# A change to a kernel

A Trainium2 kernel in Tile for eight cores. Each change is traced through the code before it is run; then its result is given, and at the end why.

## The inputs

From the reference program:

~~~python
kernel_name = 'mk_adj_ffn_d1_adj_r2_12a894'
_drawn_inputs = setup_float32
def setup_float32(seed: int=0):
    np.random.seed(seed)
    _w = jnp.asarray
    def _rec_inputs():
        import jax
        import jax.numpy as jnp
        _gk = jax.random.key(0)
        x = -0.0005207 + 1.001 * jax.random.normal(jax.random.fold_in(_gk, 1), (4096, 128), jnp.float32)
        _a = jax.random.bernoulli(jax.random.fold_in(_gk, 2), 0.00195312, (4096, 4096))
        _af = _a.astype(jnp.float32)
        adj = _af
        return (x, adj)
    x, adj = _rec_inputs()
    def _L0_gnn_setup():
        import jax, jax.numpy as jnp
        import numpy as np
        N, M, D = (4096, 4096, 128)
        GAMMA = 0.1
        NEG = -9000000000000000.0
        XAVIER_GAIN = 1.414
        key = jax.random.key(0)
        k1, k2, k3, k4, k5 = jax.random.split(key, 5)
        input1 = jax.random.normal(k1, (N, D), dtype=jnp.float32)
        input2 = jax.random.normal(k2, (M, D), dtype=jnp.float32)
        adj = (jax.random.uniform(k3, (N, M)) < 0.004).astype(jnp.float32)
        std = XAVIER_GAIN * float(np.sqrt(2.0 / (D + 1)))
        a1 = jax.random.normal(k4, (D, 1), dtype=jnp.float32) * std
        a2 = jax.random.normal(k5, (D, 1), dtype=jnp.float32) * std
        return {'input1': input1, 'input2': input2, 'adj': adj, 'a1': a1, 'a2': a2}
    _L0_gnn_all = _L0_gnn_setup()
    _L0_gnn_in = {k: v for k, v in _L0_gnn_all.items() if k in ('input2', 'a1', 'a2')}
    del _L0_gnn_all
    def _L0_ffn_setup():
        import jax, jax.numpy as jnp
        import numpy as np
        IN_CH = 128
        OUT_CH = 128
        key = jax.random.key(0)
        kx, kw, kb = jax.random.split(key, 3)
        x = jax.random.normal(kx, (8, 2048, IN_CH), dtype=jnp.float32)
        bound = 1.0 / np.sqrt(IN_CH)
        weight = jax.random.uniform(kw, (OUT_CH, IN_CH), dtype=jnp.float32, minval=-bound, maxval=bound)
        bias = jax.random.uniform(kb, (OUT_CH,), dtype=jnp.float32, minval=-bound, maxval=bound)
        return {'x': x, 'weight': weight, 'bias': bias}
    _L0_ffn_all = _L0_ffn_setup()
    _L0_ffn_in = {k: v for k, v in _L0_ffn_all.items() if k in ('weight', 'bias')}
    del _L0_ffn_all
    return {'x': x, 'adj': adj, 'L0_gnn_input2': _L0_gnn_in['input2'], 'L0_gnn_a1': _L0_gnn_in['a1'], 'L0_gnn_a2': _L0_gnn_in['a2'], 'L0_ffn_weight': _L0_ffn_in['weight'], 'L0_ffn_bias': _L0_ffn_in['bias']}
def setup_float32(seed=0):
    import zlib
    import numpy as np
    out = dict(_drawn_inputs(seed))
    spreads = {}
    factors = {'L0_ffn_bias': 3.466}
    for name, (base, spread) in spreads.items():
        noise = np.random.default_rng([zlib.crc32(name.encode()), seed]).standard_normal(out[name].shape)
        drawn = base * np.exp(spread * noise) if base else spread * noise
        out[name] = jnp.asarray(drawn.astype(out[name].dtype))
    for name, factor in factors.items():
        out[name] = (out[name] * factor).astype(out[name].dtype)
    return out
def setup_inputs():
    return {k: jnp.asarray(v).astype(jnp.bfloat16) for k, v in setup_float32(0).items()}
~~~

## The kernel

This version passes the check below.

~~~python
import math
import concourse.bass as bass
import concourse.tile as tile
from concourse import mybir
from concourse.masks import make_identity
BF = mybir.dt.bfloat16
F32 = mybir.dt.float32
I32 = mybir.dt.int32
ALU = mybir.AluOpType
ACT = mybir.ActivationFunctionType
AX = mybir.AxisListType
ET = mybir.EngineType
PSUM = bass.MemoryType.PSUM
N_IT = 4
N_JT = 32
LOG_SCALE = 72.0 * math.log(2.0)
LN_EPS = 1e-5
T_LIMIT = 20.0
RHO_LIMIT = 2.0 ** 25
NEG_BIG = -3.0e38
DEN_TINY = 2.0 ** -110
SETS = (range(0, 6), range(6, 11), range(11, 16), range(16, 21), range(21, 26), range(26, 32))
D1, P, A, D2, D3, D4 = SETS
CUT = 11
def input_shard_spec():
    return {
        "x": (("core_a", "core_b", "hbm"), None),
        "adj": (("core_a", "core_b", "hbm"), None),
    }
def kernel(tc, ins, outs):
    nc = tc.nc
    x, adj, vin = ins["x"], ins["adj"], ins["L0_gnn_input2"]
    a1, a2, wf, bias = ins["L0_gnn_a1"], ins["L0_gnn_a2"], ins["L0_ffn_weight"], ins["L0_ffn_bias"]
    out = outs[0]
    with (
        tc.tile_pool(name="const", bufs=1) as cp,
        tc.tile_pool(name="big", bufs=1) as bp,
        tc.tile_pool(name="work", bufs=2) as wp,
        tc.tile_pool(name="dram", bufs=1, space=bass.MemoryType.DRAM) as dp,
        tc.tile_pool(name="tp", bufs=2, space=PSUM) as tpp,
        tc.tile_pool(name="acc", bufs=1, space=PSUM) as accp,
        tc.tile_pool(name="misc", bufs=1, space=PSUM) as mp,
        tc.manual_schedule(engines={ET.PE, ET.DVE, ET.Activation, ET.SP, ET.Pool}),
    ):
        nc.scalar.preload_act_table_set("natural_log_exp_and_others")
        xs = cp.tile([128, N_IT, 128], BF, name="xs")
        nc.sync.dma_start(out=xs[:], in_=x[:, :].rearrange("(t p) d -> p t d", p=128))
        a1s = cp.tile([128, 1], BF, name="a1s")
        a2s = cp.tile([128, 1], BF, name="a2s")
        nc.scalar.dma_start(out=a1s[:], in_=a1[:, :])
        nc.scalar.dma_start(out=a2s[:], in_=a2[:, :])
        ws = cp.tile([128, 128], BF, name="ws")
        nc.scalar.dma_start(out=ws[:], in_=wf[:, :])
        bs = cp.tile([1, 128], BF, name="bs")
        nc.scalar.dma_start(out=bs[:], in_=bias[:].rearrange("(a d) -> a d", a=1))
        vT = [bp.tile([128, 1, 2048], BF, name=f"vT{h}") for h in range(2)]
        for h in range(2):
            nc.sync.dma_start_transpose(out=vT[h][:], in_=vin[h * 2048:(h + 1) * 2048, :])
        PIECES = {it: (((0, N_JT),) if it == 2 else ((0, CUT), (CUT, N_JT))) for it in range(N_IT)}
        aTt = {}
        for it in range(N_IT):
            for lo, hi in PIECES[it]:
                aTt[it, lo] = bp.tile([128, hi - lo, 128], BF, name=f"aT{it}_{lo}")
                nc.sync.dma_start_transpose(out=aTt[it, lo][:], in_=adj[it * 128:(it + 1) * 128, lo * 128:hi * 128])
        def aT(it, lo, hi):
            for a, b in PIECES[it]:
                if a <= lo and hi <= b:
                    return aTt[it, a][:, lo - a:hi - a, :]
        warm = cp.tile([128, 128], BF, name="warm")
        nc.vector.memset(warm[:], 1.0)
        ones = cp.tile([128, 512], BF, name="ones")
        nc.vector.memset(ones[:], 1.0)
        nls = cp.tile([128, 1], F32, name="nls")
        nc.vector.memset(nls[:], -LOG_SCALE)
        epsc = cp.tile([128, 1], F32, name="epsc")
        nc.vector.memset(epsc[:], LN_EPS)
        tiny = cp.tile([128, 1], F32, name="tiny")
        nc.vector.memset(tiny[:], 1e-30)
        tinyd = cp.tile([128, 1], F32, name="tinyd")
        nc.vector.memset(tinyd[:], DEN_TINY * 2.0 ** 40)
        ident = cp.tile([128, 128], BF, name="ident")
        make_identity(nc, ident[:])
        identf = cp.tile([128, 128], F32, name="identf")
        make_identity(nc, identf[:])
        va = []
        for g in range(4):
            vg = bp.tile([128, 8, 130], BF, name=f"va{g}")
            nc.gpsimd.memset(vg[:, :, 128:130], 1.0)
            va.append(vg)
        wm = accp.tile([128, 512], F32, name="wm", tag="acc2")
        for _ in range(42):
            nc.tensor.matmul(wm[:, 0:128], lhsT=warm[:], rhs=warm[:], start=True, stop=True)
        ea = cp.tile([128, N_JT], F32, name="ea")
        eb = cp.tile([128, N_JT], F32, name="eb")
        t_all = cp.tile([128, N_JT], F32, name="t_all")
        t2 = cp.tile([128, N_JT], F32, name="t2")
        tps = mp.tile([128, N_JT], F32, name="tps", tag="m")
        tvs, accs = {}, {}
        def v_cols(jt):
            return vT[jt // 16][:, 0, (jt % 16) * 128:(jt % 16) * 128 + 128]
        def v_dot(g):
            for jt in range(g * 8, g * 8 + 8):
                nc.tensor.matmul(tps[:, jt:jt + 1], lhsT=v_cols(jt), rhs=a2s[:],
                                 start=(jt == 0), stop=(jt % 8 == 7), skip_group_check=True)
        def v_back(g):
            tvs[g] = tpp.tile([128, 1024], BF, name="tv", tag="tp")
            for b in range(8):
                nc.tensor.transpose(tvs[g][:, b * 128:(b + 1) * 128], v_cols(g * 8 + b), ident[:])
        def v_aug(g):
            nc.scalar.activation(va[g][:, :, 0:128], tvs[g][:].rearrange("p (b d) -> p b d", b=8), ACT.Copy)
        def v_exp(h):
            hs = slice(h * 16, (h + 1) * 16)
            nc.scalar.activation(ea[:, hs], tps[:, hs], ACT.Exp, bias=nls[:])
            nc.scalar.activation(eb[:, hs], tps[:, hs], ACT.Exp, bias=nls[:], scale=0.2)
        def product(it, jts, lhs, reg, first, last):
            if it not in accs:
                accs[it] = accp.tile([128, 512], F32, name=f"acc{it}", tag=f"acc{it}")
            for jt in jts:
                nc.tensor.matmul(accs[it][:, reg * 256:reg * 256 + 129], lhsT=lhs(jt),
                                 rhs=va[jt // 8][:, jt % 8, 0:129],
                                 start=(first and jt == 0), stop=(last and jt == N_JT - 1), skip_group_check=True)
        LO, HI = range(0, CUT), range(CUT, N_JT)
        def agg(it, jts=range(N_JT)):
            product(it, jts, lambda jt: aT(it, jt, jt + 1)[:, 0, :], 0, True, True)
        a1r = cp.tile([128, 128], BF, name="a1r")
        a1f = cp.tile([128, 1], F32, name="a1f")
        st = cp.tile([128, N_IT, 6], F32, name="st")
        mv = cp.tile([128, N_IT, 2], F32, name="mv")
        rs = cp.tile([128, N_IT], F32, name="rs")
        xn = cp.tile([128, N_IT, 128], BF, name="xn")
        xT = cp.tile([128, 512], BF, name="xT")
        rho = cp.tile([128, 512], BF, name="rho")
        chk = cp.tile([128, 2], F32, name="chk")
        xmb = cp.tile([128, N_IT, 128], F32, name="xmb")
        x0 = cp.tile([128, N_IT, 128], F32, name="x0")
        us = [bp.tile([128, len(r), 512], BF, name=f"u{r[0]}") for r in SETS]
        def u(jt):
            for r, t in zip(SETS, us):
                if jt in r:
                    return t[:, jt - r[0], :]
        def upper(eng, jts):
            for jt in jts:
                eng.tensor_scalar(out=u(jt), in0=rho[:], scalar1=ea[:, jt:jt + 1], scalar2=eb[:, jt:jt + 1],
                                  op0=ALU.mult, op1=ALU.max)
        def upper_act(jts):
            lrs = [wp.tile([128, 512], F32, name="lr", bufs=4) for _ in jts]
            for jt, lr in zip(jts, lrs):
                nc.scalar.activation(lr[:], sp[:], ACT.Relu, bias=t_all[:, jt:jt + 1])
            for jt, lr in zip(jts, lrs):
                nc.scalar.activation(u(jt), lr[:], ACT.Exp, scale=0.8, bias=t2[:, jt:jt + 1])
        for t in range(N_IT):
            nc.vector.bn_stats(out=st[:, t, :], in_=xs[:, t, :])
        for t in range(N_IT):
            nc.vector.bn_aggr(out=mv[:, t, :], in_=st[:, t, :])
        nc.scalar.activation(rs[:], mv[:, :, 1], ACT.Ln, bias=epsc[:])
        nc.scalar.activation(rs[:], rs[:], ACT.Exp, scale=-0.5)
        wst = cp.tile([128, 1], F32, name="wst")
        wc = cp.tile([128, 128], BF, name="wc")
        nc.scalar.activation(wc[:], ws[:], ACT.Copy, scale=1.0 / 128.0, accum_out=wst[:])
        nc.gpsimd.tensor_scalar(out=wc[:], in0=ws[:], scalar1=wst[:], scalar2=None, op0=ALU.subtract)
        nc.vector.tensor_copy(out=a1f[:], in_=a1s[:])
        nc.vector.tensor_scalar(out=a1r[:], in0=ones[:, 0:128], scalar1=a1f[:], scalar2=None, op0=ALU.mult)
        for t in range(N_IT):
            nc.vector.tensor_scalar(out=xn[:, t, :], in0=xs[:, t, :], scalar1=mv[:, t, 0:1], scalar2=rs[:, t:t + 1],
                                    op0=ALU.subtract, op1=ALU.mult)
        def center(its):
            for it in its:
                nc.vector.tensor_scalar(out=x0[:, it, :], in0=xs[:, it, :], scalar1=mv[:, it, 0:1], scalar2=None,
                                        op0=ALU.subtract)
        misc = accp.tile([128, 512], F32, name="misc", tag="acc3")
        bb = cp.tile([128, 128], F32, name="bb")
        wT = cp.tile([128, 128], BF, name="wT")
        nc.tensor.matmul(misc[:, 128:256], lhsT=ones[0:1, 0:128], rhs=bs[:], start=True, stop=True)
        v_back(0)
        tx = tpp.tile([128, 1024], BF, name="tx", tag="tp")
        for t in range(N_IT):
            nc.tensor.transpose(tx[:, t * 128:(t + 1) * 128], xn[:, t, :], ident[:])
        nc.vector.tensor_copy(out=xT[:], in_=tx[:, 0:512])
        v_dot(0)
        v_dot(1)
        sp = mp.tile([128, 512], F32, name="sp", tag="sp")
        nc.tensor.matmul(sp[:], lhsT=a1r[:], rhs=xT[:], start=True, stop=True)
        nc.scalar.activation(bb[:], misc[:, 128:256], ACT.Copy)
        v_aug(0)
        v_exp(0)
        center(range(0, 2))
        for it in range(N_IT):
            nc.vector.tensor_scalar(out=xmb[:, it, :], in0=bb[:], scalar1=mv[:, it, 0:1], scalar2=None, op0=ALU.add)
        nc.scalar.activation(rho[:], sp[:], ACT.Exp, scale=0.8, accum_out=chk[:, 0:1])
        v_dot(2)
        v_dot(3)
        v_back(1)
        v_back(2)
        okc = cp.tile([128, 2], BF, name="okc")
        flag = cp.tile([1, 1], I32, name="flag")
        upper(nc.vector, range(0, 1))
        nc.vector.tensor_reduce(out=chk[:, 1:2], in_=tps[:], axis=AX.X, op=ALU.max, apply_absolute_value=True)
        upper(nc.vector, range(1, 2))
        nc.vector.tensor_scalar(out=okc[:, 0:1], in0=chk[:, 1:2], scalar1=T_LIMIT, scalar2=None, op0=ALU.is_le)
        nc.vector.scalar_tensor_tensor(out=okc[:, 1:2], in0=chk[:, 0:1], scalar=RHO_LIMIT, in1=okc[:, 0:1],
                                       op0=ALU.is_le, op1=ALU.mult)
        nc.tensor.matmul(misc[0:1, 0:1], lhsT=okc[:, 1:2], rhs=ones[:, 0:1], start=True, stop=True)
        v_exp(1)
        nc.scalar.activation(t_all[:], tps[:], ACT.Copy)
        v_aug(1)
        agg(0, LO[:8])
        upper(nc.gpsimd, P)
        upper(nc.vector, range(2, 3))
        nc.vector.tensor_scalar(out=flag[:], in0=misc[0:1, 0:1], scalar1=127.5, scalar2=None, op0=ALU.is_lt)
        nc.vector.tensor_scalar(out=t2[:], in0=t_all[:], scalar1=0.2, scalar2=-LOG_SCALE, op0=ALU.mult, op1=ALU.add)
        upper(nc.vector, D1[3:])
        v_back(3)
        agg(0, LO[8:])
        tw = tpp.tile([128, 1024], BF, name="tw", tag="tp")
        nc.tensor.transpose(tw[:, 0:128], wc[:], ident[:])
        v_aug(2)
        v_aug(3)
        upper_act(A[:2])
        nc.scalar.activation(wT[:], tw[:, 0:128], ACT.Copy)
        upper_act(A[2:])
        unsafe = nc.values_load(flag[0:1, 0:1], engines=[ET.DVE, ET.SP, ET.Activation], min_val=0, max_val=1)
        with tc.If(unsafe > 0):
            t_dram = dp.tile([4096], F32, name="t_dram")
            m_dram = dp.tile([512], F32, name="m_dram")
            with tc.tile_pool(name="slow", bufs=1) as fp:
                nc.sync.dma_start(out=t_dram[:].rearrange("(c p) -> p c", p=128), in_=t_all[:])
                s_bc = fp.tile([128, 512], F32, name="s_bc")
                nc.scalar.activation(s_bc[:], sp[:], ACT.Copy)
                t_bc = fp.tile([128, 1024], F32, name="t_bc")
                rows = fp.tile([128, 1024], BF, name="rows")
                pen = fp.tile([128, 1024], F32, name="pen")
                mt = fp.tile([128, N_IT, 4], F32, name="mt")
                for g in range(4):
                    gs = slice(g * 1024, (g + 1) * 1024)
                    nc.sync.dma_start(out=t_bc[:], in_=t_dram[gs].rearrange("(a n) -> a n", a=1).broadcast_to([128, 1024]))
                    for it in range(N_IT):
                        nc.sync.dma_start(out=rows[:], in_=adj[it * 128:(it + 1) * 128, gs])
                        nc.vector.tensor_scalar(out=pen[:], in0=rows[:], scalar1=0.0, scalar2=NEG_BIG,
                                                op0=ALU.is_le, op1=ALU.mult)
                        nc.vector.tensor_tensor(out=pen[:], in0=pen[:], in1=t_bc[:], op=ALU.add)
                        nc.vector.tensor_reduce(out=mt[:, it, g:g + 1], in_=pen[:], axis=AX.X, op=ALU.max)
                mt2 = fp.tile([128, N_IT], F32, name="mt2")
                nc.vector.tensor_reduce(out=mt2[:], in_=mt[:], axis=AX.X, op=ALU.max)
                nc.sync.dma_start(out=m_dram[:].rearrange("(t p) -> p t", p=128), in_=mt2[:])
                m = fp.tile([128, 512], F32, name="m")
                nc.sync.dma_start(out=m[:], in_=m_dram[:].rearrange("(a n) -> a n", a=1).broadcast_to([128, 512]))
                nc.vector.tensor_tensor(out=m[:], in0=m[:], in1=s_bc[:], op=ALU.add)
                nc.vector.scalar_tensor_tensor(out=m[:], in0=m[:], scalar=0.2, in1=m[:], op0=ALU.mult, op1=ALU.max)
                for jt in range(N_JT):
                    z = fp.tile([128, 512], F32, name="z")
                    nc.vector.tensor_scalar(out=z[:], in0=s_bc[:], scalar1=t_all[:, jt:jt + 1], scalar2=None, op0=ALU.add)
                    nc.vector.scalar_tensor_tensor(out=z[:], in0=z[:], scalar=0.2, in1=z[:], op0=ALU.mult, op1=ALU.max)
                    nc.vector.tensor_tensor(out=z[:], in0=z[:], in1=m[:], op=ALU.subtract)
                    nc.vector.tensor_scalar(out=z[:], in0=z[:], scalar1=0.0, scalar2=-200.0, op0=ALU.min, op1=ALU.max)
                    nc.scalar.activation(z[:], z[:], ACT.Exp, bias=nls[:])
                    nc.vector.tensor_copy(out=u(jt), in_=z[:])
        ys, qs = {}, {}
        def epi_y(it):
            qs[it] = wp.tile([128, 2], F32, name="q", bufs=4)
            ys[it] = wp.tile([128, 128], F32, name="y", bufs=4)
            nc.scalar.activation(ys[it][:], accs[it][:, 0:128], ACT.Copy, scale=0.9)
            last = it == N_IT - 1
            nc.scalar.activation(qs[it][:, 0:1], accs[it][:, 128:129], ACT.Ln, scale=0.1 * (1.0 if last else 2.0 ** 40),
                                 bias=tiny[:])
            if last:
                nc.scalar.activation(qs[it][:, 0:1], qs[it][:, 0:1], ACT.Exp, scale=-1.0)
        def epi_yx(it):
            nc.gpsimd.tensor_tensor(out=ys[it][:], in0=ys[it][:], in1=x0[:, it, :], op=ALU.add)
        mine = bp.tile([128, N_IT, 128], BF, name="mine")
        every = bp.tile([128, N_IT, 1024], BF, name="every")
        w = [bp.tile([128, N_JT, 128], BF, name=f"w{it}") for it in range(N_IT)]
        def weights(it, lo, hi):
            for r, t in zip(SETS, us):
                if lo in r:
                    nc.vector.tensor_tensor(out=w[it][:, lo:hi, :], in0=aT(it, lo, hi),
                                            in1=t[:, lo - r[0]:hi - r[0], it * 128:(it + 1) * 128], op=ALU.min)
        def att(it, jts):
            product(it, jts, lambda jt: w[it][:, jt, :], 1, False, True)
        N_ALT = 2
        zs, rss, svs, zTs = {}, {}, {}, {}
        incs = []
        def epi_c(it):
            q, den = qs[it], accs[it][:, 384:385]
            if it < N_IT - 1:
                nc.scalar.activation(q[:, 1:2], den, ACT.Ln, bias=tinyd[:], scale=2.0 ** 40)
                nc.scalar.activation(q[:, 1:2], q[:, 1:2], ACT.Exp, scale=-1.0, bias=q[:, 0:1])
            else:
                nc.vector.tensor_scalar(out=q[:, 1:2], in0=den, scalar1=DEN_TINY, scalar2=q[:, 0:1],
                                        op0=ALU.max, op1=ALU.mult)
                nc.vector.reciprocal(out=q[:, 1:2], in_=q[:, 1:2])
        def epi_z(it):
            z = zs[it] = wp.tile([128, 128], F32, name="z", bufs=4)
            if it < N_ALT:
                cn = wp.tile([128, 128], F32, name="cn")
                nc.scalar.activation(cn[:], accs[it][:, 256:384], ACT.Copy, scale=qs[it][:, 1:2])
                nc.gpsimd.tensor_tensor(out=z[:], in0=cn[:], in1=ys[it][:], op=ALU.add)
            else:
                nc.vector.scalar_tensor_tensor(out=z[:], in0=accs[it][:, 256:384], scalar=qs[it][:, 1:2],
                                               in1=ys[it][:], op0=ALU.mult, op1=ALU.add)
            nc.gpsimd.tensor_tensor(out=xmb[:, it, :], in0=z[:], in1=xmb[:, it, :], op=ALU.add)
        def epi_bn(it):
            svs[it] = wp.tile([128, 8], F32, name="sv", bufs=4)
            nc.vector.bn_stats(out=svs[it][:, 0:6], in_=zs[it][:])
        def epi_ag(it):
            nc.vector.bn_aggr(out=svs[it][:, 6:8], in_=svs[it][:, 0:6])
        def epi_t(it):
            t = tpp.tile([128, 512], F32, name="zT", tag="tp")
            nc.tensor.transpose(t[:, 0:128], zs[it][:], identf[:])
            zTs[it] = wp.tile([128, 128], BF, name="zTs", bufs=4)
            if it < N_IT - 1:
                nc.scalar.activation(zTs[it][:], t[:, 0:128], ACT.Copy)
            else:
                nc.vector.tensor_copy(out=zTs[it][:], in_=t[:, 0:128])
        def epi_r(it):
            r = rss[it] = wp.tile([128, 1], F32, name="rr", bufs=4)
            nc.scalar.activation(r[:], svs[it][:, 7:8], ACT.Ln, bias=epsc[:])
            nc.scalar.activation(r[:], r[:], ACT.Exp, scale=-0.5)
        def epi_f(it):
            nc.tensor.matmul(accs[it][:, 0:128], lhsT=zTs[it][:], rhs=wT[:], start=True, stop=True)
        def wts(it, r):
            weights(it, r[0], r[-1] + 1)
        def step(it, r):
            wts(it, r)
            att(it, r)
        def upper_safe(r):
            with tc.If(unsafe == 0):
                upper(nc.vector, r)
        step(0, D1)
        agg(0, HI)
        upper_safe(D2)
        step(0, D2)
        agg(1, LO)
        step(1, D1)
        upper_safe(D3)
        agg(1, HI)
        step(0, D3)
        step(1, D2)
        step(1, D3)
        upper_safe(D4[:3])
        step(0, A)
        step(1, A)
        step(0, P)
        step(1, P)
        epi_y(0)
        epi_yx(0)
        epi_y(1)
        epi_yx(1)
        upper_safe(D4[3:])
        center(range(2, N_IT))
        agg(2)
        epi_y(2)
        epi_yx(2)
        step(0, D4)
        epi_c(0)
        epi_z(0)
        step(1, D4)
        epi_c(1)
        epi_z(1)
        step(2, D1)
        step(2, P)
        step(2, A)
        step(2, D2)
        agg(3, LO)
        agg(3, HI)
        wts(2, D3)
        wts(2, D4)
        epi_bn(0)
        epi_ag(0)
        epi_bn(1)
        epi_ag(1)
        epi_r(0)
        epi_r(1)
        epi_y(3)
        epi_t(0)
        epi_t(1)
        att(2, D3)
        att(2, D4)
        epi_f(0)
        epi_f(1)
        with tc.collective(replica_groups=[list(range(8))], shared_outs=[every[:]], sems=N_IT) as cc:
            def epi_o(it):
                nc.vector.scalar_tensor_tensor(out=mine[:, it, :], in0=accs[it][:, 0:128], scalar=rss[it][:],
                                               in1=xmb[:, it, :], op0=ALU.mult, op1=ALU.add)
                incs.append(cc.remote_dma_broadcast_einops(every[:, it], mine[:, it], remote_sem=cc.sems[it],
                                                           repeat="R (a b) f -> S (R a) (b f)", sizes={"a": 16, "b": 8}))
            step(3, D1)
            step(3, P)
            step(3, A)
            step(3, D2)
            step(3, D3)
            epi_o(0)
            epi_o(1)
            epi_c(2)
            epi_yx(3)
            wts(3, D4)
            epi_z(2)
            epi_bn(2)
            epi_ag(2)
            epi_t(2)
            epi_r(2)
            att(3, D4)
            epi_f(2)
            epi_c(3)
            epi_z(3)
            epi_bn(3)
            epi_o(2)
            epi_ag(3)
            epi_r(3)
            epi_t(3)
            epi_f(3)
            epi_o(3)
            for it in range(N_IT):
                cc.wait_inc(cc.sems[it], incs[it], acquire=[every[:, it]])
                nc.sync.dma_start(out=out[:, :].rearrange("(r t a b) d -> t r a (b d)", r=8, a=16, b=8)[it],
                                  in_=every[:, it])
~~~

## The check

Each version is built for the chip and then run in the instruction-level simulator with its race detector on. The run must end, and the outputs must be finite and agree with the reference within bounds. A version can fail by a data race, a semaphore race, a deadlock, NaN or inf, wrong values, a read of memory that it has not written, or a refusal by the build. The simulator fills memory that was never written with NaN and refuses most reads of bytes that still belong to an earlier tile. Tile gives a tile its slot at its first write; tiles of one tag take their slots in the order in which the code first writes them, while other ready work may be reordered; a deadlock over slots is found when the kernel is built.

## Change 1, to the kernel above

~~~diff
--- before.py
+++ after.py
@@ -102,12 +102,17 @@
             for jt in range(g * 8, g * 8 + 8):
                 nc.tensor.matmul(tps[:, jt:jt + 1], lhsT=v_cols(jt), rhs=a2s[:],
                                  start=(jt == 0), stop=(jt % 8 == 7), skip_group_check=True)
-        def v_back(g):
-            tvs[g] = tpp.tile([128, 1024], BF, name="tv", tag="tp")
-            for b in range(8):
+        def v_back(g, bs=range(8)):
+            if g not in tvs:
+                tvs[g] = tpp.tile([128, 1024], BF, name="tv", tag="tp")
+            for b in bs:
                 nc.tensor.transpose(tvs[g][:, b * 128:(b + 1) * 128], v_cols(g * 8 + b), ident[:])
-        def v_aug(g):
-            nc.scalar.activation(va[g][:, :, 0:128], tvs[g][:].rearrange("p (b d) -> p b d", b=8), ACT.Copy)
+        def v_aug(g, eng=None):
+            src = tvs[g][:].rearrange("p (b d) -> p b d", b=8)
+            if eng is None:
+                nc.scalar.activation(va[g][:, :, 0:128], src, ACT.Copy)
+            else:
+                eng.tensor_copy(out=va[g][:, :, 0:128], in_=src)
         def v_exp(h):
             hs = slice(h * 16, (h + 1) * 16)
             nc.scalar.activation(ea[:, hs], tps[:, hs], ACT.Exp, bias=nls[:])
@@ -163,33 +168,37 @@
         for t in range(N_IT):
             nc.vector.tensor_scalar(out=xn[:, t, :], in0=xs[:, t, :], scalar1=mv[:, t, 0:1], scalar2=rs[:, t:t + 1],
                                     op0=ALU.subtract, op1=ALU.mult)
-        def center(its):
+        def center(eng, its):
             for it in its:
-                nc.vector.tensor_scalar(out=x0[:, it, :], in0=xs[:, it, :], scalar1=mv[:, it, 0:1], scalar2=None,
-                                        op0=ALU.subtract)
+                eng.tensor_scalar(out=x0[:, it, :], in0=xs[:, it, :], scalar1=mv[:, it, 0:1], scalar2=None,
+                                  op0=ALU.subtract)
+        def mean_bias(its):
+            for it in its:
+                nc.gpsimd.tensor_scalar(out=xmb[:, it, :], in0=bb[:], scalar1=mv[:, it, 0:1], scalar2=None,
+                                        op0=ALU.add)
         misc = accp.tile([128, 512], F32, name="misc", tag="acc3")
         bb = cp.tile([128, 128], F32, name="bb")
         wT = cp.tile([128, 128], BF, name="wT")
         nc.tensor.matmul(misc[:, 128:256], lhsT=ones[0:1, 0:128], rhs=bs[:], start=True, stop=True)
-        v_back(0)
+        nc.scalar.activation(bb[:], misc[:, 128:256], ACT.Copy)
+        v_dot(0)
+        v_dot(1)
+        v_exp(0)
         tx = tpp.tile([128, 1024], BF, name="tx", tag="tp")
         for t in range(N_IT):
             nc.tensor.transpose(tx[:, t * 128:(t + 1) * 128], xn[:, t, :], ident[:])
+        center(nc.vector, range(0, 2))
         nc.vector.tensor_copy(out=xT[:], in_=tx[:, 0:512])
-        v_dot(0)
-        v_dot(1)
+        v_back(0)
         sp = mp.tile([128, 512], F32, name="sp", tag="sp")
         nc.tensor.matmul(sp[:], lhsT=a1r[:], rhs=xT[:], start=True, stop=True)
-        nc.scalar.activation(bb[:], misc[:, 128:256], ACT.Copy)
-        v_aug(0)
-        v_exp(0)
-        center(range(0, 2))
-        for it in range(N_IT):
-            nc.vector.tensor_scalar(out=xmb[:, it, :], in0=bb[:], scalar1=mv[:, it, 0:1], scalar2=None, op0=ALU.add)
+        v_aug(0, nc.vector)
+        mean_bias(range(0, 1))
+        v_back(1)
+        v_aug(1, nc.gpsimd)
         nc.scalar.activation(rho[:], sp[:], ACT.Exp, scale=0.8, accum_out=chk[:, 0:1])
         v_dot(2)
         v_dot(3)
-        v_back(1)
         v_back(2)
         okc = cp.tile([128, 2], BF, name="okc")
         flag = cp.tile([1, 1], I32, name="flag")
@@ -202,15 +211,13 @@
         nc.tensor.matmul(misc[0:1, 0:1], lhsT=okc[:, 1:2], rhs=ones[:, 0:1], start=True, stop=True)
         v_exp(1)
         nc.scalar.activation(t_all[:], tps[:], ACT.Copy)
-        v_aug(1)
-        agg(0, LO[:8])
+        agg(0, LO)
         upper(nc.gpsimd, P)
         upper(nc.vector, range(2, 3))
         nc.vector.tensor_scalar(out=flag[:], in0=misc[0:1, 0:1], scalar1=127.5, scalar2=None, op0=ALU.is_lt)
         nc.vector.tensor_scalar(out=t2[:], in0=t_all[:], scalar1=0.2, scalar2=-LOG_SCALE, op0=ALU.mult, op1=ALU.add)
         upper(nc.vector, D1[3:])
         v_back(3)
-        agg(0, LO[8:])
         tw = tpp.tile([128, 1024], BF, name="tw", tag="tp")
         nc.tensor.transpose(tw[:, 0:128], wc[:], ident[:])
         v_aug(2)
@@ -258,7 +265,11 @@
         def epi_y(it):
             qs[it] = wp.tile([128, 2], F32, name="q", bufs=4)
             ys[it] = wp.tile([128, 128], F32, name="y", bufs=4)
-            nc.scalar.activation(ys[it][:], accs[it][:, 0:128], ACT.Copy, scale=0.9)
+            if it == N_IT - 1:
+                nc.vector.scalar_tensor_tensor(out=ys[it][:], in0=accs[it][:, 0:128], scalar=0.9, in1=x0[:, it, :],
+                                               op0=ALU.mult, op1=ALU.add)
+            else:
+                nc.scalar.activation(ys[it][:], accs[it][:, 0:128], ACT.Copy, scale=0.9)
             last = it == N_IT - 1
             nc.scalar.activation(qs[it][:, 0:1], accs[it][:, 128:129], ACT.Ln, scale=0.1 * (1.0 if last else 2.0 ** 40),
                                  bias=tiny[:])
@@ -342,11 +353,12 @@
         step(0, P)
         step(1, P)
         epi_y(0)
+        mean_bias(range(1, N_IT))
         epi_yx(0)
         epi_y(1)
         epi_yx(1)
+        center(nc.gpsimd, range(2, N_IT))
         upper_safe(D4[3:])
-        center(range(2, N_IT))
         agg(2)
         epi_y(2)
         epi_yx(2)
@@ -379,8 +391,13 @@
         epi_f(1)
         with tc.collective(replica_groups=[list(range(8))], shared_outs=[every[:]], sems=N_IT) as cc:
             def epi_o(it):
-                nc.vector.scalar_tensor_tensor(out=mine[:, it, :], in0=accs[it][:, 0:128], scalar=rss[it][:],
-                                               in1=xmb[:, it, :], op0=ALU.mult, op1=ALU.add)
+                if it == 2:
+                    fr = wp.tile([128, 128], F32, name="fr")
+                    nc.scalar.activation(fr[:], accs[it][:, 0:128], ACT.Copy, scale=rss[it][:])
+                    nc.gpsimd.tensor_tensor(out=mine[:, it, :], in0=fr[:], in1=xmb[:, it, :], op=ALU.add)
+                else:
+                    nc.vector.scalar_tensor_tensor(out=mine[:, it, :], in0=accs[it][:, 0:128], scalar=rss[it][:],
+                                                   in1=xmb[:, it, :], op0=ALU.mult, op1=ALU.add)
                 incs.append(cc.remote_dma_broadcast_einops(every[:, it], mine[:, it], remote_sem=cc.sems[it],
                                                            repeat="R (a b) f -> S (R a) (b f)", sizes={"a": 16, "b": 8}))
             step(3, D1)
@@ -391,7 +408,6 @@
             epi_o(0)
             epi_o(1)
             epi_c(2)
-            epi_yx(3)
             wts(3, D4)
             epi_z(2)
             epi_bn(2)
@@ -400,10 +416,10 @@
             epi_r(2)
             att(3, D4)
             epi_f(2)
+            epi_o(2)
             epi_c(3)
             epi_z(3)
             epi_bn(3)
-            epi_o(2)
             epi_ag(3)
             epi_r(3)
             epi_t(3)
~~~

### Trace

1. The diff, hunk by hunk.
 - `v_back(g, bs)` creates `tvs[g]` (PSUM, tag "tp", bufs 2) only if it is absent. `v_aug(g, eng)` can issue `eng.tensor_copy` from `tvs[g]` to `va[g]`.
 - `center` takes an engine. A new `mean_bias(its)` writes `xmb` on Pool from `bb` and `mv`.
 - The prologue is reordered: the `bb` copy, `v_dot(0)`, `v_dot(1)` and `v_exp(0)` come first, then `tx`, `center` on DVE, `xT`, `v_back(0)`, `sp`, `v_aug(0, nc.vector)`, `mean_bias(range(0, 1))`, `v_back(1)`, `v_aug(1, nc.gpsimd)`.
 - The ACT `v_aug(1)` is removed, and `agg(0, LO)` runs as one piece.
 - `epi_y(3)` folds `x0` in on DVE, and `epi_yx(3)` is removed.
 - `mean_bias(range(1, N_IT))` and `center(nc.gpsimd, range(2, N_IT))` are placed among the epilogues.
 - `epi_o(2)` is split over ACT and Pool through a new tile `fr` (`wp`, SBUF), and is called before `epi_c(3)`.

2. The "tp" slots. First writes now come in the order tx, tv0, tv1, tv2, tv3, tw, then the zT tiles. With two slots: tx in 0, tv0 in 1, tv1 in 0, tv2 in 1, tv3 in 0, tw in 1. Can a first write wait on a reader that lies behind it? tv1 needs the `xT` copy of `tx[:, 0:512]`, which is on DVE right behind the two instructions of `center(nc.vector, range(0, 2))`. tv2 needs `v_aug(0, nc.vector)`, which precedes `v_back(2)` in the code and waits only for `v_back(0)`. tv3 needs the reader of tv1, which is `v_aug(1, nc.gpsimd)`, issued before it. tw needs `v_aug(2)`, which follows tw's first write in the code but sits on ACT, behind `v_exp(1)` and the `t_all` copy; neither of those waits on tw. No cycle appears. Sizes are unchanged: 1024 bf16 is 2 KiB, one bank.

3. What is the operand of `v_aug(0, nc.vector)`? The line is `eng.tensor_copy(out=va[g][:, :, 0:128], in_=src)` with `src = tvs[g][:].rearrange(...)`. DVE reads one bf16 PSUM operand and writes SBUF; the Trainium skill's PSUM page lets VectorE read any dtype at a multiple of its element size. The shapes agree: [128, 8, 128] on both sides. This call is legal.

4. The same function with `eng = nc.gpsimd`, for `v_aug(1, nc.gpsimd)`: where does `tvs[1]` live? `tvs[g] = tpp.tile([128, 1024], BF, name="tv", tag="tp")`, and `tpp` is `tc.tile_pool(name="tp", bufs=2, space=PSUM)`. PE's `nc.tensor.transpose(tvs[g][...])` fills it, and PE can write nowhere but PSUM. So the Pool instruction's `in_` is a PSUM operand, [128, 8, 128] bf16. The PSUM page of the Trainium skill says that GpSimd cannot touch PSUM at all, having no read or write port to it, and that a GpSimd operation with a PSUM operand fails the compiler back end's verifier. Does anything route the call elsewhere? It names `nc.gpsimd` directly, not `nc.any`, so the instruction stays on Pool. It is also unconditional: it stands outside `tc.If` and outside any loop. This is a fault on every schedule, and it is met when the kernel is built.

5. The remaining Pool additions. `mean_bias` reads `bb[:]` and `mv[:, it, 0:1]` (both `cp`, SBUF) and writes `xmb` (SBUF), all float32. `bb` is written by ACT from `misc[:, 128:256]` earlier in the code. It covers `range(0, 1)` and later `range(1, N_IT)`, so all four slices are written; the first in-place use of slice 1 is in `epi_z(1)`, after the second call. This closes.

6. `center(nc.gpsimd, range(2, N_IT))` reads `xs` and `mv` and writes `x0[:, 2]` and `x0[:, 3]`, all in SBUF. Slice 2 is read by `epi_yx(2)` and slice 3 by the new line in `epi_y(3)`; both come later in the code. Slices 0 and 1 come from the DVE call in the prologue, before `epi_yx(0)`. Every slice is written first.

7. `epi_y(3)`: `scalar_tensor_tensor(in0=accs[it][:, 0:128], scalar=0.9, in1=x0[:, it, :])` has one PSUM input and one SBUF input, within DVE's limit of one PSUM tensor. It gives 0.9·acc + x0, the sum that the ACT copy followed by `epi_yx(3)` gave. The removed `epi_yx(3)` therefore leaves no term missing or doubled.

8. `epi_o(2)`: ACT writes `fr` from `accs[2][:, 0:128]` with scale `rss[2]`, and Pool adds `xmb[:, 2]` into `mine[:, 2]`. Pool's operands are `fr`, `xmb` and `mine`, all in SBUF, so the PSUM rule is kept here by way of `fr`. The call follows `epi_f(2)` and `epi_r(2)`. `incs` is still appended in the order 0, 1, 2, 3, so `incs[it]` matches `cc.sems[it]`. `fr` adds at most 2 × 512 bytes per partition; growth is small.

9. The moved reads. `v_exp(0)` reads `tps[:, 0:16]`, which `v_dot(0)` and `v_dot(1)` write just before, and `nls` is set earlier. Only jt 0 uses `start`, so `v_dot(2)` and `v_dot(3)` clear no bits. `agg(0, LO)` spans jt 0 to 10, needing `va[0]` and `va[1]`; jt 8 to 10 take `va[1]`, whose only writer of columns 0 to 127 is now the Pool copy of step 4. The order is sound, but it rests on the illegal instruction.

10. Weighing. Slots, values and the collective's order show no fault in the printed lines. The Pool copy out of `tvs[1]` is certain on every schedule and is met before any run. The forecast is that the build refuses the kernel at `v_aug(1, nc.gpsimd)` because a GpSimd instruction has a PSUM operand.

Verdict before the run: the build refuses it (chance of passing: 3 in 100).

### Result

The version was refused by the build.

~~~text
ValueError: I-313 (InstTensorCopy): ins[0], tensor 'tv_304', is in PSUM, which the Pool engine (nc.gpsimd) cannot read or write, and the compiler refuses it. Issue this instruction on nc.vector or nc.scalar, or give it a tensor in SBUF
~~~

## Why change 1 failed

Another version passed the same check. Against the failing version:

~~~diff
--- before.py
+++ after.py
@@ -193,10 +193,10 @@
         sp = mp.tile([128, 512], F32, name="sp", tag="sp")
         nc.tensor.matmul(sp[:], lhsT=a1r[:], rhs=xT[:], start=True, stop=True)
         v_aug(0, nc.vector)
-        mean_bias(range(0, 1))
+        mean_bias(range(0, 2))
         v_back(1)
-        v_aug(1, nc.gpsimd)
         nc.scalar.activation(rho[:], sp[:], ACT.Exp, scale=0.8, accum_out=chk[:, 0:1])
+        v_aug(1)
         v_dot(2)
         v_dot(3)
         v_back(2)
@@ -353,7 +353,7 @@
         step(0, P)
         step(1, P)
         epi_y(0)
-        mean_bias(range(1, N_IT))
+        mean_bias(range(2, N_IT))
         epi_yx(0)
         epi_y(1)
         epi_yx(1)
~~~

The change gives `v_aug` an engine argument, `eng.tensor_copy(out=va[g][:, :, 0:128], in_=src)`, and calls `v_aug(1, nc.gpsimd)`. There `src` is a view of `tvs[1]`, allocated by `tpp.tile([128, 1024], BF, name="tv", tag="tp")`, and `tpp` is opened with `space=PSUM`. So a Pool instruction takes a PSUM tile as its input. The build stops at I-313, an `InstTensorCopy` whose `ins[0]`, `tv_304`, "is in PSUM, which the Pool engine (nc.gpsimd) cannot read or write". The message gives only the name `tv`, not the group; the printed code has one Pool call on such a tile, so it is that one.

The deciding rule stands in the message, and the PSUM page of the Trainium skill states it too: GpSimd has no read or write port to PSUM.

The repair drops `v_aug(1, nc.gpsimd)` and calls `v_aug(1)` after the `rho` activation. With `eng` left at None, the copy is an ACT activation, and ScalarE may read PSUM. This cures the fault, since the illegal operand is gone, and does not merely quiet the check. Moving `mean_bias` of tile 1 earlier, from the later call into the prologue, touches only SBUF and has no part in the refusal.

On a chip. The build refuses this version, so no program exists and nothing reaches a chip.

The trace in hindsight. The forecast was right. Step 4 decided it: it traced `tvs[1]` to the pool opened with `space=PSUM`, saw that the call names `nc.gpsimd` directly, and noted that it is unconditional. 

Recounted: 1024 bf16 elements are 2 KiB, one bank; `fr` is 128 float32, 512 bytes, and two buffers give the 2 × 512 of step 8; jt 8 to 10 do fall in `va[1]`, as step 9 says.

The refusal by itself settles none of the other doubts. The passing version keeps the new order of tv tiles, the DVE `v_aug(0, nc.vector)`, the Pool `center` and `mean_bias`, and the split `epi_o(2)`, so those passed there, with the ACT copy of `tvs[1]` in place and issued later.

To carry over. When a change moves a copy to `nc.gpsimd`, or lets a helper take the engine as an argument, follow each operand of each call on `nc.gpsimd` back to its pool and check that none is a PSUM tile.
